# A change to a kernel

A Trainium2 kernel in Tile. Each change is traced through the code before it is run; then its result is given, and at the end why.

## The inputs

From the reference program:

~~~python
kernel_name = 'mk_conv_seq_d2_conv_nchw384_93e2cc'
def setup_inputs(seed: int = 0):
    np.random.seed(seed)
    _w = jnp.asarray
    def _rec_inputs():
        import jax
        import jax.numpy as jnp
        _gk = jax.random.key(seed)
        x = 7.572e-06 + 1 * jax.random.normal(jax.random.fold_in(_gk, 1), (32, 384, 28, 28), jnp.float32)
        return x
    x = _rec_inputs()
    def _L0_conv_setup():
        import jax, jax.numpy as jnp
        import numpy as np
        C = 384
        H = 4 * C
        EPS_LN = 1e-06
        EPS_GRN = 1e-06
        key = jax.random.key(seed)
        ks = jax.random.split(key, 8)
        x = jax.random.normal(ks[0], (32, C, 28, 28), dtype=jnp.float32)
        dw_w = jax.random.normal(ks[1], (C, 1, 7, 7), dtype=jnp.float32) * 0.02
        dw_b = jnp.zeros((C,), dtype=jnp.float32)
        ln_g = jnp.ones((C,), dtype=jnp.float32)
        ln_b = jnp.zeros((C,), dtype=jnp.float32)
        w1 = jax.random.normal(ks[2], (C, H), dtype=jnp.float32) * 0.02
        b1 = jnp.zeros((H,), dtype=jnp.float32)
        grn_g = jnp.zeros((H,), dtype=jnp.float32)
        grn_b = jnp.zeros((H,), dtype=jnp.float32)
        w2 = jax.random.normal(ks[3], (H, C), dtype=jnp.float32) * 0.02
        b2 = jnp.zeros((C,), dtype=jnp.float32)
        return {'x': x, 'dw_w': dw_w, 'dw_b': dw_b, 'ln_g': ln_g, 'ln_b': ln_b, 'w1': w1, 'b1': b1, 'grn_g': grn_g, 'grn_b': grn_b, 'w2': w2, 'b2': b2}
    _L0_conv_all = _L0_conv_setup()
    _L0_conv_in = {k: v for k, v in _L0_conv_all.items() if k in ('dw_w', 'dw_b', 'ln_g', 'ln_b', 'w1', 'b1', 'grn_g', 'grn_b', 'w2', 'b2', )}
    del _L0_conv_all
    def _L1_conv_setup():
        import jax, jax.numpy as jnp
        import numpy as np
        B, C, H, W_SP = (32, 384, 64, 64)
        R = 8
        STD = 0.02
        key = jax.random.key(seed)
        ks = jax.random.split(key, 6)
        return {'x': jax.random.normal(ks[0], (B, C, H, W_SP), dtype=jnp.float32), 'W1': jax.random.normal(ks[1], (R, C), dtype=jnp.float32) * STD, 'W2_1': jax.random.normal(ks[2], (R, C // R), dtype=jnp.float32) * STD, 'W2_2': jax.random.normal(ks[3], (R,), dtype=jnp.float32) * STD, 'W3': jax.random.normal(ks[4], (R, C), dtype=jnp.float32) * STD, 'Wfc': jax.random.normal(ks[5], (C, 3 * R), dtype=jnp.float32) * STD}
    _L1_conv_all = _L1_conv_setup()
    _L1_conv_in = {k: v for k, v in _L1_conv_all.items() if k in ('W1', 'W2_1', 'W2_2', 'W3', 'Wfc', )}
    del _L1_conv_all
    return {
        "x": x,
        "L0_conv_dw_w": _L0_conv_in["dw_w"],
        "L0_conv_dw_b": _L0_conv_in["dw_b"],
        "L0_conv_ln_g": _L0_conv_in["ln_g"],
        "L0_conv_ln_b": _L0_conv_in["ln_b"],
        "L0_conv_w1": _L0_conv_in["w1"],
        "L0_conv_b1": _L0_conv_in["b1"],
        "L0_conv_grn_g": _L0_conv_in["grn_g"],
        "L0_conv_grn_b": _L0_conv_in["grn_b"],
        "L0_conv_w2": _L0_conv_in["w2"],
        "L0_conv_b2": _L0_conv_in["b2"],
        "L1_conv_W1": _L1_conv_in["W1"],
        "L1_conv_W2_1": _L1_conv_in["W2_1"],
        "L1_conv_W2_2": _L1_conv_in["W2_2"],
        "L1_conv_W3": _L1_conv_in["W3"],
        "L1_conv_Wfc": _L1_conv_in["Wfc"],
    }
~~~

## The kernel

This version passes the check below.

~~~python
from contextlib import ExitStack
import concourse.bass as bass
import concourse.tile as tile
from concourse import mybir
from concourse.masks import make_identity
from concourse._compat import with_exitstack
F32 = mybir.dt.float32
AF = mybir.ActivationFunctionType
ALU = mybir.AluOpType
AX = mybir.AxisListType
P = 128
C = 384
CB = C // P
FF = 4 * C
FB = FF // P
HW = 28
NT = HW * HW
NH = NT // 2
RH = HW // 2
R = 8
EPS = 1e-6
RW = 4
NJ = HW // RW
PW = P // RW
XC = 32
TC = 8
YC = 16
NB = P // XC
REACH = 3 * PW
MW = P + 2 * REACH
FL = MW + P
NLAST = XC // YC
FORMS = (
    ("p", None, "2b", "1b", ALU.subtract),
    ("q", None, "1a", "1b", ALU.add),
    ("w", "1b", "0b", "1b", ALU.add),
    ("r", None, "q", "2b", ALU.subtract),
    ("s", None, "r", "2a", ALU.subtract),
    ("t", None, "0b", "q", ALU.add),
    ("u", None, "t", "0a", ALU.add),
    ("v", None, "u", "2a", ALU.subtract),
    ("x", "0a", "v", "w", ALU.subtract),
    ("z", "0b", "v", "2b", ALU.subtract),
)
EARLY = 7
SLOTS = 6
STEPS = (
    ("0b", "+10-11", "G", 1, "-0b+1b"),
    ("0a", "+00", "D", 1, "-1a+0a"),
    ("p", "-20+21", "B", 1, "-2b"),
    ("s", "-02", "E", 1, "+0a"),
    ("r", "+02-20+21", "B", 0, "+2a"),
    ("2a", "-02+20+22", "E", 0, "+2a"),
    ("1a", "+01+20-21", "B", 0, "+0a"),
    ("t", "+00+10-11", "C", 1, "+0b"),
    ("x", "+20", "A", 1, "+2a"),
    ("u", "-00-10-12", "C", 0, "-1a"),
    ("v", "-12-20", "A", 0, "+1a"),
    ("w", "-11+20", "F", 1, "+1a-1b"),
    ("z", "+12", "A", 0, "-1b"),
    ("q", "+00-01-02+10-11", "B", 0, "-0b"),
    ("2b", "+12+20-21-22", "A", 0, "-2b"),
)
NS = len(STEPS)
UPSTEPS = (
    ("x", "+20", "A", 1, (("A", "copy", "2a"),)),
    ("p", "+20-21", "B", 1, (("B", "copy", "2b"),)),
    ("s", "-02", "C", 1, (("C", "copy", "0a"),)),
    ("v", "-12-20", "A", 0, (("A", "sub", "2b"),)),
    ("r", "-02+20-21", "B", 0, (("B", "sub", "2a"),)),
    ("2a", "-02+20+22", "C", 0, (("C", "add", "2a"),)),
    ("w", "-11+20", "A", 0, (("A", "copy", "E"),)),
    ("1a", "-01-20+21", "B", 0, (("B", "rsub", "E"),)),
    ("z", "-12", "D", 1, (("D", "add", "2b"),)),
    ("0b", "-10+11", "A", 0, (("A", "copy", "1b"), ("D", "rsub", "1b"))),
    ("0a", "-00", "B", 0, (("B", "sub", "0a"),)),
    ("t", "+00+10-11", "H", 1, (("H", "add", "E"),)),
    ("q", "-00+01+02-10+11", "A", 0, (("A", "plus", "0b"),)),
    ("u", "+00+10+12", "B", 0, (("B", "minus", "1a"),)),
    ("2b", "-12-20+21+22", "F", 1, (("F", "add", "2b"),)),
)
KT = FB // 3
def terms(text):
    return [
        (1 if text[i] == "+" else -1, int(text[i + 1]), text[i + 2])
        for i in range(0, len(text), 3)
    ]
@with_exitstack
def convnext_gate_kernel(
    ctx: ExitStack,
    tc: tile.TileContext,
    x: bass.AP,
    dw_w: bass.AP,
    cvec: bass.AP,
    w1: bass.AP,
    fvec: bass.AP,
    w2: bass.AP,
    aw: bass.AP,
    w22: bass.AP,
    wfcT: bass.AP,
    out: bass.AP,
):
    nc = tc.nc
    B = x.shape[0]
    N = NJ * B
    const = ctx.enter_context(tc.tile_pool(name="const", bufs=1))
    dram = ctx.enter_context(tc.tile_pool(name="dram", bufs=1, space=bass.MemoryType.DRAM))
    smp = ctx.enter_context(tc.tile_pool(name="smp", bufs=3))
    pss = ctx.enter_context(tc.tile_pool(name="pss", bufs=1, space=bass.MemoryType.PSUM))
    def small(name):
        return pss.tile([P, 512], F32, tag="small", name=name)
    fs = [dram.tile([P, FL], F32, name=f"fs_{cb}") for cb in range(CB)]
    NY = C // YC
    yd = dram.tile([P, NY - NLAST, B, NJ * YC], F32, name="yd")
    u1d = dram.tile([KT, P, NS, P], F32, name="u1d")
    u2d = dram.tile([NS, P, KT * P], F32, name="u2d")
    yl = dram.tile([P, NLAST, B, NJ * YC], F32, name="yl")
    dww = const.tile([P, CB, 49], F32, name="dww")
    nc.sync.dma_start(dww, dw_w.rearrange("(cb p) t -> p cb t", p=P))
    ident = const.tile([P, P], F32, name="ident")
    make_identity(nc, ident)
    cv = const.tile([P, 5, CB], F32, name="cv")
    nc.sync.dma_start(cv, cvec.rearrange("v (cb p) -> p v cb", p=P))
    _, lng_t, lnb_t, b2_t, w21_t = (cv[:, i, :] for i in range(5))
    fv = const.tile([P, 3, FB], F32, name="fv")
    b1_t, gg_t, gb_t = (fv[:, i, :] for i in range(3))
    ones_f = const.tile([P, P], F32, name="ones_f")
    nc.gpsimd.memset(ones_f, 1.0 / FF)
    eps_t = const.tile([P, 1], F32, name="eps_t")
    nc.gpsimd.memset(eps_t, EPS)
    yip = ctx.enter_context(tc.tile_pool(name="yip", bufs=1))
    yis = {}
    with ExitStack() as one:
        tp = one.enter_context(tc.tile_pool(name="tp", bufs=1))
        xip = one.enter_context(tc.tile_pool(name="xip", bufs=4))
        xtp = one.enter_context(tc.tile_pool(name="xtp", bufs=2))
        ufp = one.enter_context(tc.tile_pool(name="ufp", bufs=2))
        ycp = one.enter_context(tc.tile_pool(name="ycp", bufs=2))
        psx = one.enter_context(tc.tile_pool(name="psx", bufs=3, space=bass.MemoryType.PSUM))
        psc = one.enter_context(tc.tile_pool(name="psc", bufs=4, space=bass.MemoryType.PSUM))
        dwb = tp.tile([P, C], F32, name="dwb")
        nc.sync.dma_start(dwb, cvec[0:1, :].broadcast_to([P, C]))
        w1s = tp.tile([P, CB, FF], F32, name="w1s")
        w2s = tp.tile([P, FB, C], F32, name="w2s")
        tab = tp.tile([P, CB, FL], F32, name="tab")
        nc.vector.memset(tab, 0.0)
        t0 = REACH + P - 1 - 3 * PW - 3
        for cb in range(CB):
            nc.vector.tensor_copy(
                tab[:, cb, t0 : t0 + 7 * PW].rearrange("p (y x) -> p y x", x=PW)[:, :, :7],
                dww[:, cb, :].rearrange("p (y x) -> p y x", x=7),
            )
            nc.sync.dma_start(fs[cb], tab[:, cb, :])
        NT2 = 3
        T0 = P - REACH
        tmat = [tp.tile([P, TC, T0 + MW], F32, name=f"tmat_{i}") for i in range(NT2)]
        for t in tmat:
            nc.gpsimd.memset(t[:, :, :T0], 0.0)
        NK = C // TC
        def load_t(s):
            base = fs[s * TC // P]
            c0 = s * TC % P
            nc.sync.dma_start(
                tmat[s % NT2][:, :, T0:],
                bass.AP(
                    tensor=base.tensor,
                    offset=base.offset + c0 * FL,
                    ap=[[1, P], [FL, TC], [1, MW]],
                ),
            )
        NPAD = 2
        xpad = [tp.tile([P, HW, PW], F32, name=f"xpad_{i}") for i in range(NPAD)]
        for t in xpad:
            nc.gpsimd.memset(t[:, :, HW:], 0.0)
        NX = C // XC
        NG = B // NB
        GT = NX * NG
        xis = {}
        def load_x(i):
            k, g = divmod(i, NG)
            t = xis[i] = xip.tile([P, NT], F32, tag="xi", name=f"xi_{i}")
            base = x[g * NB, k * XC : k * XC + 1, :]
            nc.sync.dma_start(
                t,
                bass.AP(
                    tensor=base.tensor,
                    offset=base.offset,
                    ap=[[NT, XC], [C * NT, NB], [1, NT]],
                ),
            )
        def pad_x(i):
            nc.gpsimd.tensor_copy(
                xpad[i % NPAD][:, :, :HW], xis.pop(i).rearrange("p (r w) -> p r w", w=HW)
            )
        def turn_x(i, h, xt):
            g = i % NG
            xv = xt.rearrange("p c (j b) -> p j c b", j=NJ)
            j0, j1 = 4 * h, min(NJ, 4 * h + 4)
            pt = psx.tile([P, 4, P], F32, tag="pt", name=f"pt_{i}_{h}")
            for j in range(j0, j1):
                nc.tensor.transpose(
                    pt[:, j - j0, :],
                    xpad[i % NPAD][:, j * RW : (j + 1) * RW, :].rearrange("p r w -> p (r w)"),
                    ident,
                )
            nc.vector.tensor_copy(
                xv[:, j0:j1, :, g * NB : (g + 1) * NB],
                pt[:, : j1 - j0, :].rearrange("p j (c q) -> p j c q", q=NB),
            )
        def new_xt(k):
            return xtp.tile([P, XC, N], F32, tag="xt", name=f"xt_{k}")
        w1v = w1s.rearrange("p k (t m c) -> p t k m c", m=3, c=P)
        w2v = w2s.rearrange("p (t k) (m c) -> p t k m c", k=3, m=CB)
        def form_w(name, wv, text, dst):
            t = ufp.tile([P, KT, P], F32, tag="uf", name=name)
            for n, (sg, m, k) in enumerate(terms(text)):
                blk = wv[:, :, int(k), m, :]
                if n == 0:
                    nc.gpsimd.tensor_scalar(t, blk, float(sg), None, ALU.mult)
                else:
                    nc.gpsimd.tensor_tensor(t, t, blk, ALU.add if sg > 0 else ALU.subtract)
            nc.sync.dma_start(dst, t)
        for s in range(2):
            load_t(s)
        for i in range(4):
            load_x(i)
        nc.sync.dma_start(w1s, w1.rearrange("(cb p) f -> p cb f", p=P))
        xt = new_xt(0)
        for i in range(NG):
            pad_x(i)
            if i + 4 < GT:
                load_x(i + 4)
            for h in range(2):
                turn_x(i, h, xt)
        nc.sync.dma_start(w2s, w2.rearrange("(fb p) c -> p fb c", p=P))
        nc.sync.dma_start(fv, fvec.rearrange("v (fb p) -> p v fb", p=P))
        SK = XC // TC
        GS = NG // SK
        for s in range(NK):
            k, si = divmod(s, SK)
            if s + 2 < NK:
                load_t(s + 2)
            if si == 0:
                xn = new_xt(k + 1) if k + 1 < NX else None
            if s % 2 == 0:
                kt = s // 2
                yc = ycp.tile([P, B, NJ, YC], F32, tag="yc", name=f"yc_{kt}")
            t = tmat[s % NT2]
            for c2 in range(TC // 2):
                pc = psc.tile([P, 2, 256], F32, tag="pc", name=f"pc_{s}_{c2}")
                for ci in range(2):
                    c = 2 * c2 + ci
                    xc = xt[:, si * TC + c, :]
                    nc.tensor.matmul(pc[:, ci, :N], t[:, c, P : 2 * P], xc, start=True, stop=False)
                    nc.tensor.matmul(
                        pc[:REACH, ci, : N - B], t[:, c, 2 * P :], xc[:, B:], start=False, stop=False
                    )
                    nc.tensor.matmul(
                        pc[:, ci, B:N], t[:, c, :P], xc[:, : N - B], start=False, stop=True
                    )
                cc = s * TC + 2 * c2
                cy = cc % YC
                if c2 % 2:
                    nc.vector.tensor_tensor(
                        yc[:, :, :, cy : cy + 2].rearrange("p b j c -> p c j b"),
                        pc[:, :, :N].rearrange("p c (j b) -> p c j b", j=NJ),
                        dwb[:, cc : cc + 2].unsqueeze(2).unsqueeze(3).to_broadcast([P, 2, NJ, B]),
                        ALU.add,
                    )
                else:
                    for ci in range(2):
                        nc.scalar.activation(
                            yc[:, :, :, cy + ci].rearrange("p b j -> p j b"),
                            pc[:, ci, :N].rearrange("p (j b) -> p j b", j=NJ),
                            AF.Identity,
                            bias=dwb[:, cc + ci : cc + ci + 1],
                            scale=1.0,
                        )
                if xn is not None:
                    g, h = divmod(si * (TC // 2) + c2, 2)
                    i = (k + 1) * NG + g
                    if h == 0:
                        pad_x(i)
                        if i + 4 < GT:
                            load_x(i + 4)
                    turn_x(i, h, xn)
            if s % 2:
                yv = yc.rearrange("p b j c -> p b (j c)")
                if kt < NY - NLAST:
                    nc.sync.dma_start(yd[:, kt], yv)
                else:
                    nc.sync.dma_start(yl[:, kt - (NY - NLAST)], yv)
                    nc.vector.tensor_copy(yis[0][:, kt], yc[:, 0])
                if kt == NY - NLAST - 1:
                    yi = yis[0] = yip.tile([P, NY, NJ, YC], F32, tag="yi", name="yi_0")
                    nc.sync.dma_start(
                        yi[:, : NY - NLAST].rearrange("p k j c -> p k (j c)"), yd[:, :, 0, :]
                    )
            if si == SK - 1:
                xt = xn
            i = s // 2 - 2
            if 0 <= i < NS:
                if s % 2 == 0:
                    form_w(f"u1_{i}", w1v, UPSTEPS[i][1], u1d[:, :, i, :].rearrange("t p c -> p t c"))
                else:
                    form_w(
                        f"u2_{i}", w2v, STEPS[i][1], u2d[i].rearrange("p (t c) -> p t c", c=P)
                    )
    xp = ctx.enter_context(tc.tile_pool(name="xp", bufs=2))
    ynp = ctx.enter_context(tc.tile_pool(name="ynp", bufs=3))
    accp = ctx.enter_context(tc.tile_pool(name="accp", bufs=1))
    yp = ctx.enter_context(tc.tile_pool(name="yp", bufs=2))
    dp = ctx.enter_context(tc.tile_pool(name="dp", bufs=SLOTS))
    up1 = ctx.enter_context(tc.tile_pool(name="up1", bufs=2))
    up2 = ctx.enter_context(tc.tile_pool(name="up2", bufs=6))
    tep = ctx.enter_context(tc.tile_pool(name="tep", bufs=2))
    junkp = ctx.enter_context(tc.tile_pool(name="junkp", bufs=1))
    psz = ctx.enter_context(tc.tile_pool(name="psz", bufs=7, space=bass.MemoryType.PSUM))
    def bank(name):
        return psz.tile([P, 512], F32, tag="pz", name=name)
    gate = const.tile([P, 3, CB, 3 * R], F32, name="gate")
    nc.vector.memset(gate, 0.0)
    awt = const.tile([P, 2, CB, R], F32, name="awt")
    nc.sync.dma_start(awt, aw.rearrange("v (cb p) r -> p v cb r", p=P))
    nc.vector.tensor_scalar(gate[:, 0, :, 0:R], awt[:, 0], 1.0 / NT, None, ALU.mult)
    nc.vector.tensor_copy(gate[:, 2, :, 2 * R : 3 * R], awt[:, 1])
    w22b = const.tile([P, R], F32, name="w22b")
    nc.sync.dma_start(w22b, w22.broadcast_to([P, R]))
    grp = const.tile([P, CB, R], F32, name="grp")
    for cb in range(CB):
        nc.vector.tensor_scalar(grp[:, cb, :], w22b, w21_t[:, cb : cb + 1], None, ALU.mult)
    G = C // R
    grp_a = const.tile([P, CB, R], F32, name="grp_a")
    nc.gpsimd.affine_select(
        out=grp_a, in_=grp, pattern=[[P, CB], [-G, R]], compare_op=ALU.is_ge,
        fill=0.0, base=0, channel_multiplier=1,
    )
    grp_b = const.tile([P, CB, R], F32, name="grp_b")
    nc.gpsimd.affine_select(
        out=grp_b, in_=grp_a, pattern=[[-P, CB], [G, R]], compare_op=ALU.is_ge,
        fill=0.0, base=G - 1, channel_multiplier=-1,
    )
    nc.vector.tensor_copy(gate[:, 1, :, R : 2 * R], grp_b)
    wfc = const.tile([3 * R, C], F32, name="wfc")
    nc.sync.dma_start(wfc, wfcT)
    x_tiles, yts, sts, accs, pts, feats = {}, {}, {}, {}, {}, {}
    ssqs, gscs, gates, ys, ops = {}, {}, {}, {}, {}
    def load_x(b):
        xt = x_tiles[b] = xp.tile([P, CB, NT], F32, tag="x", name=f"x_{b}")
        nc.sync.dma_start(xt, x[b].rearrange("(cb p) n -> p cb n", p=P))
    def load_y(b):
        yi = yis[b] = yip.tile([P, NY, NJ, YC], F32, tag="yi", name=f"yi_{b}")
        yk = yi.rearrange("p k j c -> p k (j c)")
        nc.sync.dma_start(yk[:, : NY - NLAST], yd[:, :, b, :])
        nc.sync.dma_start(yk[:, NY - NLAST :], yl[:, :, b, :])
    def stats(b):
        bs = smp.tile([P, NJ, 6], F32, tag="bs", name=f"bs_{b}")
        mv = sts[b] = smp.tile([P, NJ, 2], F32, tag="mv", name=f"mv_{b}")
        for j in range(NJ):
            nc.vector.bn_stats(bs[:, j, :], yis[b][:, :, j, :])
        for j in range(NJ):
            nc.vector.bn_aggr(mv[:, j, :], bs[:, j, :])
    def std(b):
        mv = sts[b]
        sd = smp.tile([P, NJ], F32, tag="sd", name=f"sd_{b}")
        nc.scalar.activation(sd, mv[:, :, 1], AF.Sqrt, bias=eps_t, scale=1.0)
        rstd = smp.tile([P, NJ], F32, tag="rstd", name=f"rstd_{b}")
        nc.vector.reciprocal(rstd, sd)
        nmr = smp.tile([P, NJ], F32, tag="nmr", name=f"nmr_{b}")
        nc.vector.scalar_tensor_tensor(nmr, mv[:, :, 0], -1.0, rstd, ALU.mult, ALU.mult)
        sts[b] = rstd, nmr
    def turn(b, j):
        rstd, nmr = sts[b]
        h = j // 4
        if j == 0:
            accs[b] = accp.tile([P, CB, NT], F32, tag="acc", name=f"acc_{b}")
        if j % 4 == 0:
            pts[b] = [bank(f"py_{b}_{h}_{cb}") for cb in range(CB)]
        yn = ynp.tile([P, C], F32, tag="yn", name=f"yn_{b}_{j}")
        nc.scalar.activation(
            yn.rearrange("p (k c) -> p k c", c=YC), yis[b][:, :, j, :],
            AF.Identity, bias=nmr[:, j : j + 1], scale=rstd[:, j : j + 1],
        )
        for cb in range(CB):
            nc.tensor.transpose(
                pts[b][cb][:, j % 4 * P : (j % 4 + 1) * P], yn[:, cb * P : (cb + 1) * P], ident
            )
        if j % 4 < 3 and j < NJ - 1:
            return
        for cb in range(CB):
            nc.scalar.activation(
                accs[b][:, cb, h * 4 * RW * HW : (j + 1) * RW * HW].rearrange(
                    "p (r w) -> p r w", w=HW
                ),
                pts[b][cb][:, : (j % 4 + 1) * P]
                .rearrange("p (j q) -> p j q", q=P)[:, :, ::-1]
                .rearrange("p j (r w) -> p j r w", w=PW)[:, :, :, :HW],
                AF.Identity,
                bias=lnb_t[:, cb : cb + 1],
                scale=lng_t[:, cb : cb + 1],
            )
    def forms_up(b):
        acc = accs.pop(b)
        o = feats[b] = {
            f"{k}{'ab'[h]}": acc[:, k, h * NH : (h + 1) * NH] for k in range(CB) for h in range(2)
        }
        af = accp.tile([P, len(FORMS) - 1, NH], F32, tag="af", name=f"af_{b}")
        n = 0
        for name, place, in0, in1, op in FORMS:
            if name == "w":
                d = o[place]
            else:
                d = af[:, n, :]
                n += 1
            nc.gpsimd.tensor_tensor(d, o[in0], o[in1], op)
            o[name] = d
    def run(hooks, key):
        for fn in hooks.get(key, ()):
            fn()
    def gelu(b, f):
        y = ys[b][:, f, :]
        nc.scalar.activation(y, y, AF.Gelu, bias=b1_t[:, f : f + 1], scale=1.0)
    def square(b, f):
        if f == 0:
            ssqs[b] = smp.tile([P, FB], F32, tag="ssq", name=f"ssq_{b}")
        junk = junkp.tile([P, NT], F32, tag="junk", name=f"junk_{b}_{f}")
        nc.scalar.activation(junk, ys[b][:, f, :], AF.Square, accum_out=ssqs[b][:, f : f + 1])
    def up(b):
        o = feats.pop(b)
        ym = ys[b] = yp.tile([P, FB, NT], F32, tag="y", name=f"y_{b}")
        for t in range(KT):
            wt = up1.tile([P, NS, P], F32, tag="u1", name=f"u1_{b}_{t}")
            nc.sync.dma_start(wt, u1d[t])
            banks = {}
            z = {
                f"{m}{'ab'[h]}": ym[:, 3 * t + m, h * NH : (h + 1) * NH]
                for m in range(3)
                for h in range(2)
            }
            z["E"] = tep.tile([P, NH], F32, tag="te", name=f"te_{b}_{t}")
            for i, (opnd, _, bk, first, acts) in enumerate(UPSTEPS):
                if first:
                    banks[bk] = bank(f"ph_{b}_{t}_{bk}")
                nc.tensor.matmul(
                    banks[bk][:, :NH], wt[:, i, :], o[opnd],
                    start=(first == 1), stop=True, skip_group_check=True,
                )
                for src, how, to in acts:
                    p, d = banks[src][:, :NH], z[to]
                    if how == "copy":
                        nc.scalar.activation(d, p, AF.Identity)
                    elif how == "add":
                        nc.vector.tensor_tensor(d, d, p, ALU.add)
                    elif how == "sub":
                        nc.vector.tensor_tensor(d, d, p, ALU.subtract)
                    elif how == "rsub":
                        nc.vector.tensor_tensor(d, p, d, ALU.subtract)
                    elif how == "plus":
                        nc.vector.tensor_tensor(d, p, z["E"], ALU.add)
                    else:
                        nc.vector.tensor_tensor(d, p, z["E"], ALU.subtract)
                if i in (3, 7, 11):
                    m = (i - 3) // 4
                    if t >= 1:
                        gelu(b, 3 * (t - 1) + m)
                    if t >= 2:
                        square(b, 3 * (t - 2) + m)
    def grn(b):
        ssq = ssqs.pop(b)
        gx = smp.tile([P, FB], F32, tag="gx", name=f"gx_{b}")
        nc.scalar.activation(gx, ssq, AF.Sqrt)
        gs = smp.tile([P, 1], F32, tag="gs", name=f"gs_{b}")
        nc.vector.tensor_reduce(gs, gx, AX.X, ALU.add)
        pg = small(f"pg_{b}")
        nc.tensor.matmul(pg[:, 0:1], ones_f, gs, start=True, stop=True)
        ge = smp.tile([P, 1], F32, tag="ge", name=f"ge_{b}")
        nc.vector.tensor_scalar(ge, pg[:, 0:1], EPS, None, ALU.add)
        gr = smp.tile([P, 1], F32, tag="gr", name=f"gr_{b}")
        nc.vector.reciprocal(gr, ge)
        gn = smp.tile([P, FB], F32, tag="gn", name=f"gn_{b}")
        nc.vector.scalar_tensor_tensor(gn, gx, gr, gg_t, ALU.mult, ALU.mult)
        gsc = gscs[b] = smp.tile([P, FB], F32, tag="gsc", name=f"gsc_{b}")
        nc.vector.tensor_scalar(gsc, gn, 1.0, None, ALU.add)
    def scale(b, f):
        y = ys[b][:, f, :]
        nc.scalar.activation(
            y, y, AF.Identity, bias=gb_t[:, f : f + 1], scale=gscs[b][:, f : f + 1]
        )
    def forms(b, n0, n1):
        yv = ys[b].rearrange("p (t k) n -> p t k n", k=3)
        if n0 == 0:
            o = ops[b] = {}
            for k in range(3):
                for h in range(2):
                    o[f"{k}{'ab'[h]}"] = yv[:, :, k, h * NH : (h + 1) * NH]
        o = ops[b]
        for name, place, in0, in1, op in FORMS[n0:n1]:
            if place is None:
                d = dp.tile([P, KT, NH], F32, tag="d", name=f"d_{name}_{b}")
            else:
                d = o[place]
            nc.gpsimd.tensor_tensor(d, o[in0], o[in1], op)
            o[name] = d
    def down(b, hooks):
        xt = x_tiles.pop(b)
        o = ops[b]
        st = smp.tile([P, 2, CB], F32, tag="st", name=f"st_{b}")
        sh = smp.tile([P, CB, 2], F32, tag="sh", name=f"sh_{b}")
        left = {}
        for step in STEPS:
            for _, m, h in terms(step[4]):
                left[m, h] = left.get((m, h), 0) + 1
        made = EARLY
        banks = {}
        for i, (opnd, _, bk, first, reads) in enumerate(STEPS):
            while opnd not in o:
                forms(b, made, made + 1)
                made += 1
            wt = up2.tile([P, KT, P], F32, tag="u2", name=f"u2_{b}_{i}")
            nc.sync.dma_start(wt.rearrange("p t c -> p (t c)"), u2d[i])
            if first:
                banks[bk] = bank(f"pz_{b}_{bk}")
            pz = banks[bk]
            for t in range(KT):
                nc.tensor.matmul(
                    pz[:, :NH],
                    wt[:, t, :],
                    o[opnd][:, t, :],
                    start=(first == 1 and t == 0),
                    stop=(t == KT - 1),
                    skip_group_check=True,
                )
            for sg, m, hn in terms(reads):
                h = "ab".index(hn)
                xh = xt[:, m, h * NH : (h + 1) * NH]
                op = ALU.add if sg > 0 else ALU.subtract
                left[m, hn] -= 1
                if left[m, hn]:
                    nc.vector.tensor_tensor(xh, xh, pz[:, :NH], op)
                    continue
                nc.vector.scalar_tensor_tensor(
                    xh, xh, b2_t[:, m : m + 1], pz[:, :NH], ALU.add, op,
                    accum_out=sh[:, m, h : h + 1],
                )
                if not left[m, "ab"[1 - h]]:
                    nc.vector.tensor_reduce(st[:, 0, m : m + 1], xt[:, m, :], AX.X, ALU.max)
                    nc.vector.tensor_reduce(st[:, 1, m : m + 1], xt[:, m, :], AX.X, ALU.min)
            run(hooks, i)
        ys.pop(b)
        ops.pop(b)
        gates[b] = xt, st, sh
    def gate_store(b):
        xt, st, sh = gates.pop(b)
        pa = small(f"pa_{b}")
        cols = [(0, cb, sh[:, cb, h : h + 1]) for cb in range(CB) for h in range(2)]
        cols += [(v, cb, st[:, v - 1, cb : cb + 1]) for v in (1, 2) for cb in range(CB)]
        for n, (v, cb, col) in enumerate(cols):
            nc.tensor.matmul(
                pa[: 3 * R, 0:1], gate[:, v, cb, :], col,
                start=(n == 0), stop=(n == len(cols) - 1),
            )
        comb = smp.tile([3 * R, 1], F32, tag="comb", name=f"comb_{b}")
        nc.vector.tensor_copy(comb, pa[: 3 * R, 0:1])
        pl = small(f"pl_{b}")
        for cb in range(CB):
            nc.tensor.matmul(
                pl[:, cb : cb + 1], wfc[:, cb * P : (cb + 1) * P], comb, start=True, stop=True
            )
        lg = smp.tile([P, CB], F32, tag="lg", name=f"lg_{b}")
        nc.vector.tensor_copy(lg, pl[:, :CB])
        for cb in range(CB):
            nc.scalar.activation(
                xt[:, cb, :], xt[:, cb, :], AF.Sigmoid, bias=lg[:, cb : cb + 1], scale=1.0
            )
        nc.scalar.dma_start(out[b].rearrange("(cb p) n -> p cb n", p=P), xt)
    def beside(b):
        hooks = {}
        def at(step, fn, *args):
            hooks.setdefault(step, []).append(lambda: fn(*args))
        n = b + 1
        if n < B:
            for m in range(3):
                at(0, gelu, n, FB - 3 + m)
        if b + 2 < B:
            for j in range(NJ):
                at((0, 0, 1, 1, 2, 2, 3)[j], turn, b + 2, j)
            at(3, forms_up, b + 2)
        if b + 3 < B:
            at(3, load_y, b + 3)
        if n < B:
            for i in range(6):
                at(4 + i // 2, square, n, FB - 6 + i)
        if b + 3 < B:
            at(8, stats, b + 3)
            at(8, std, b + 3)
        if n < B:
            at(8, grn, n)
        if b >= 1:
            at(9, gate_store, b - 1)
        if b >= 1 and n < B:
            at(9, load_x, n)
        if n < B:
            for f in range(FB):
                at(10 + f // 3, scale, n, f)
            at(NS - 1, forms, n, 0, EARLY)
        return hooks
    stats(0)
    std(0)
    for j in range(NJ):
        turn(0, j)
    forms_up(0)
    if B > 1:
        load_y(1)
        stats(1)
    up(0)
    for b in range(min(2, B)):
        load_x(b)
    for f in range(FB - 3, FB):
        gelu(0, f)
    if B > 1:
        std(1)
        for j in range(NJ):
            turn(1, j)
        forms_up(1)
    for f in range(FB - 6, FB):
        square(0, f)
    grn(0)
    for f in range(FB):
        scale(0, f)
    forms(0, 0, EARLY)
    if B > 2:
        load_y(2)
        stats(2)
        std(2)
    for b in range(B):
        if b + 1 < B:
            up(b + 1)
        down(b, beside(b))
    gate_store(B - 1)
def kernel(**inputs):
    import numpy as np
    import concourse.bacc as bacc
    from concourse.bass_utils import run_bass_kernel_spmd
    def arr(name):
        return np.asarray(inputs[name])
    x = arr("x")
    B = x.shape[0]
    L0, L1 = "L0_conv_", "L1_conv_"
    arrays = {
        "x": x.reshape(B, C, NT),
        "dw_w": arr(L0 + "dw_w").reshape(C, 49),
        "cvec": np.stack(
            [arr(L0 + n) for n in ("dw_b", "ln_g", "ln_b", "b2")] + [arr(L1 + "W2_1").reshape(C)]
        ),
        "w1": arr(L0 + "w1"),
        "fvec": np.stack([arr(L0 + n) for n in ("b1", "grn_g", "grn_b")]),
        "w2": arr(L0 + "w2"),
        "aw": np.stack([arr(L1 + "W1").T, arr(L1 + "W3").T]),
        "w22": arr(L1 + "W2_2").reshape(1, R),
        "wfcT": arr(L1 + "Wfc").T,
    }
    arrays = {f"in_{k}": np.ascontiguousarray(v) for k, v in arrays.items()}
    nc = bacc.Bacc("TRN2", target_bir_lowering=False, num_devices=1)
    args = [
        nc.dram_tensor(k, v.shape, mybir.dt.from_np(v.dtype), kind="ExternalInput").ap()
        for k, v in arrays.items()
    ]
    args.append(nc.dram_tensor("out_0", (B, C, NT), F32, kind="ExternalOutput").ap())
    with tile.TileContext(nc) as tc:
        convnext_gate_kernel(tc, *args)
    r = run_bass_kernel_spmd(nc, [arrays], core_ids=[0])
    return r.results[0]["out_0"].reshape(B, C, HW, HW)
~~~

## The check

Each version is built for the chip and then run in the instruction-level simulator with its race detector on. The run must end, and the outputs must be finite and agree with the reference within bounds. A version can fail by a data race, a semaphore race, a deadlock, NaN or inf, wrong values, a read of memory that it has not written, or a refusal by the build. The simulator fills memory that was never written with NaN and refuses most reads of bytes that still belong to an earlier tile. Tile gives a tile its slot at its first write; tiles of one tag take their slots in the order in which the code first writes them, while other ready work may be reordered; a deadlock over slots is found when the kernel is built.

## Change 1, to the kernel above

~~~diff
--- before.py
+++ after.py
@@ -245,6 +245,9 @@
             if s % 2 == 0:
                 kt = s // 2
                 yc = ycp.tile([P, B, NJ, YC], F32, tag="yc", name=f"yc_{kt}")
+            if s == NK - 2:
+                warm = smp.tile([P, 1], F32, tag="warm", name="warm", bufs=1)
+                nc.scalar.activation(warm, eps_t, AF.Sqrt)
             t = tmat[s % NT2]
             for c2 in range(TC // 2):
                 pc = psc.tile([P, 2, 256], F32, tag="pc", name=f"pc_{s}_{c2}")
@@ -289,13 +292,19 @@
                 if kt < NY - NLAST:
                     nc.sync.dma_start(yd[:, kt], yv)
                 else:
-                    nc.sync.dma_start(yl[:, kt - (NY - NLAST)], yv)
+                    i = kt - (NY - NLAST)
+                    for j in range(NJ):
+                        nc.vector.bn_stats(bs0[:, j, 1 + i, :], yc[:, 0, j, :])
                     nc.vector.tensor_copy(yis[0][:, kt], yc[:, 0])
+                    nc.sync.dma_start(yl[:, i], yv)
                 if kt == NY - NLAST - 1:
                     yi = yis[0] = yip.tile([P, NY, NJ, YC], F32, tag="yi", name="yi_0")
                     nc.sync.dma_start(
                         yi[:, : NY - NLAST].rearrange("p k j c -> p k (j c)"), yd[:, :, 0, :]
                     )
+                    bs0 = smp.tile([P, NJ, 1 + NLAST, 6], F32, tag="bs0", name="bs0", bufs=1)
+                    for j in range(NJ):
+                        nc.vector.bn_stats(bs0[:, j, 0, :], yi[:, : NY - NLAST, j, :])
             if si == SK - 1:
                 xt = xn
             i = s // 2 - 2
@@ -354,10 +363,13 @@
         nc.sync.dma_start(yk[:, : NY - NLAST], yd[:, :, b, :])
         nc.sync.dma_start(yk[:, NY - NLAST :], yl[:, :, b, :])
     def stats(b):
-        bs = smp.tile([P, NJ, 6], F32, tag="bs", name=f"bs_{b}")
         mv = sts[b] = smp.tile([P, NJ, 2], F32, tag="mv", name=f"mv_{b}")
-        for j in range(NJ):
-            nc.vector.bn_stats(bs[:, j, :], yis[b][:, :, j, :])
+        if b == 0:
+            bs = bs0.rearrange("p j i v -> p j (i v)")
+        else:
+            bs = smp.tile([P, NJ, 6], F32, tag="bs", name=f"bs_{b}")
+            for j in range(NJ):
+                nc.vector.bn_stats(bs[:, j, :], yis[b][:, :, j, :])
         for j in range(NJ):
             nc.vector.bn_aggr(mv[:, j, :], bs[:, j, :])
     def std(b):
@@ -369,17 +381,23 @@
         nmr = smp.tile([P, NJ], F32, tag="nmr", name=f"nmr_{b}")
         nc.vector.scalar_tensor_tensor(nmr, mv[:, :, 0], -1.0, rstd, ALU.mult, ALU.mult)
         sts[b] = rstd, nmr
-    def turn(b, j):
+    def affine(eng, out, in_, mul, add):
+        if eng is nc.vector:
+            eng.tensor_scalar(out, in_, mul, add, ALU.mult, ALU.add)
+        else:
+            eng.activation(out, in_, AF.Identity, bias=add, scale=mul)
+    def turn(b, j, norm=nc.scalar, evac=(nc.scalar,) * CB):
         rstd, nmr = sts[b]
         h = j // 4
         if j == 0:
-            accs[b] = accp.tile([P, CB, NT], F32, tag="acc", name=f"acc_{b}")
+            pool, tag = (xp, "x") if b == 1 else (accp, "acc")
+            accs[b] = pool.tile([P, CB, NT], F32, tag=tag, name=f"acc_{b}")
         if j % 4 == 0:
             pts[b] = [bank(f"py_{b}_{h}_{cb}") for cb in range(CB)]
         yn = ynp.tile([P, C], F32, tag="yn", name=f"yn_{b}_{j}")
-        nc.scalar.activation(
-            yn.rearrange("p (k c) -> p k c", c=YC), yis[b][:, :, j, :],
-            AF.Identity, bias=nmr[:, j : j + 1], scale=rstd[:, j : j + 1],
+        affine(
+            norm, yn.rearrange("p (k c) -> p k c", c=YC), yis[b][:, :, j, :],
+            rstd[:, j : j + 1], nmr[:, j : j + 1],
         )
         for cb in range(CB):
             nc.tensor.transpose(
@@ -388,31 +406,39 @@
         if j % 4 < 3 and j < NJ - 1:
             return
         for cb in range(CB):
-            nc.scalar.activation(
+            affine(
+                evac[cb],
                 accs[b][:, cb, h * 4 * RW * HW : (j + 1) * RW * HW].rearrange(
                     "p (r w) -> p r w", w=HW
                 ),
                 pts[b][cb][:, : (j % 4 + 1) * P]
                 .rearrange("p (j q) -> p j q", q=P)[:, :, ::-1]
                 .rearrange("p j (r w) -> p j r w", w=PW)[:, :, :, :HW],
-                AF.Identity,
-                bias=lnb_t[:, cb : cb + 1],
-                scale=lng_t[:, cb : cb + 1],
-            )
-    def forms_up(b):
+                lng_t[:, cb : cb + 1],
+                lnb_t[:, cb : cb + 1],
+            )
+    def forms_up(b, eng=nc.gpsimd):
         acc = accs.pop(b)
         o = feats[b] = {
             f"{k}{'ab'[h]}": acc[:, k, h * NH : (h + 1) * NH] for k in range(CB) for h in range(2)
         }
-        af = accp.tile([P, len(FORMS) - 1, NH], F32, tag="af", name=f"af_{b}")
+        ns = len(FORMS) - 1
+        if b == 1:
+            aft = [
+                dp.tile([P, KT, NH], F32, tag="d", name=f"af_{b}_{i}") for i in range(-(-ns // KT))
+            ]
+            af = [aft[n // KT][:, n % KT, :] for n in range(ns)]
+        else:
+            aft = accp.tile([P, ns, NH], F32, tag="af", name=f"af_{b}")
+            af = [aft[:, n, :] for n in range(ns)]
         n = 0
         for name, place, in0, in1, op in FORMS:
             if name == "w":
                 d = o[place]
             else:
-                d = af[:, n, :]
+                d = af[n]
                 n += 1
-            nc.gpsimd.tensor_tensor(d, o[in0], o[in1], op)
+            eng.tensor_tensor(d, o[in0], o[in1], op)
             o[name] = d
     def run(hooks, key):
         for fn in hooks.get(key, ()):
@@ -425,7 +451,7 @@
             ssqs[b] = smp.tile([P, FB], F32, tag="ssq", name=f"ssq_{b}")
         junk = junkp.tile([P, NT], F32, tag="junk", name=f"junk_{b}_{f}")
         nc.scalar.activation(junk, ys[b][:, f, :], AF.Square, accum_out=ssqs[b][:, f : f + 1])
-    def up(b):
+    def up(b, hooks, squares=True):
         o = feats.pop(b)
         ym = ys[b] = yp.tile([P, FB, NT], F32, tag="y", name=f"y_{b}")
         for t in range(KT):
@@ -463,8 +489,9 @@
                     m = (i - 3) // 4
                     if t >= 1:
                         gelu(b, 3 * (t - 1) + m)
-                    if t >= 2:
+                    if t >= 2 and squares:
                         square(b, 3 * (t - 2) + m)
+                run(hooks, (t, i))
     def grn(b):
         ssq = ssqs.pop(b)
         gx = smp.tile([P, FB], F32, tag="gx", name=f"gx_{b}")
@@ -481,11 +508,9 @@
         nc.vector.scalar_tensor_tensor(gn, gx, gr, gg_t, ALU.mult, ALU.mult)
         gsc = gscs[b] = smp.tile([P, FB], F32, tag="gsc", name=f"gsc_{b}")
         nc.vector.tensor_scalar(gsc, gn, 1.0, None, ALU.add)
-    def scale(b, f):
+    def scale(b, f, eng=nc.scalar):
         y = ys[b][:, f, :]
-        nc.scalar.activation(
-            y, y, AF.Identity, bias=gb_t[:, f : f + 1], scale=gscs[b][:, f : f + 1]
-        )
+        affine(eng, y, y, gscs[b][:, f : f + 1], gb_t[:, f : f + 1])
     def forms(b, n0, n1):
         yv = ys[b].rearrange("p (t k) n -> p t k n", k=3)
         if n0 == 0:
@@ -551,6 +576,7 @@
         gates[b] = xt, st, sh
     def gate_store(b):
         xt, st, sh = gates.pop(b)
+        ov = out[b].rearrange("(cb p) n -> p cb n", p=P)
         pa = small(f"pa_{b}")
         cols = [(0, cb, sh[:, cb, h : h + 1]) for cb in range(CB) for h in range(2)]
         cols += [(v, cb, st[:, v - 1, cb : cb + 1]) for v in (1, 2) for cb in range(CB)]
@@ -572,12 +598,16 @@
             nc.scalar.activation(
                 xt[:, cb, :], xt[:, cb, :], AF.Sigmoid, bias=lg[:, cb : cb + 1], scale=1.0
             )
-        nc.scalar.dma_start(out[b].rearrange("(cb p) n -> p cb n", p=P), xt)
+            if b == B - 1:
+                nc.sync.dma_start(ov[:, cb, :], xt[:, cb, :])
+        if b < B - 1:
+            nc.scalar.dma_start(ov, xt)
     def beside(b):
         hooks = {}
         def at(step, fn, *args):
             hooks.setdefault(step, []).append(lambda: fn(*args))
         n = b + 1
+        last = n == B - 1
         if n < B:
             for m in range(3):
                 at(0, gelu, n, FB - 3 + m)
@@ -588,53 +618,71 @@
         if b + 3 < B:
             at(3, load_y, b + 3)
         if n < B:
-            for i in range(6):
-                at(4 + i // 2, square, n, FB - 6 + i)
+            f0 = 0 if b == 0 else FB - 6
+            for i in range(f0, FB):
+                at((i - f0) // 3 if last else 4 + (i - f0) // (2 if b else 4), square, n, i)
         if b + 3 < B:
             at(8, stats, b + 3)
             at(8, std, b + 3)
         if n < B:
-            at(8, grn, n)
-        if b >= 1:
+            at(2 if last else 8, grn, n)
+        if b >= 1 and not last:
             at(9, gate_store, b - 1)
         if b >= 1 and n < B:
             at(9, load_x, n)
         if n < B:
             for f in range(FB):
-                at(10 + f // 3, scale, n, f)
-            at(NS - 1, forms, n, 0, EARLY)
+                at((2 if last else 10) + f // 3, scale, n, f)
+            at(6 if last else NS - 1, forms, n, 0, EARLY)
+        if b >= 1 and last:
+            at(7, gate_store, b - 1)
         return hooks
+    def start_hooks():
+        h0, h1 = {}, {}
+        def at(h, t, i, fn, *args):
+            h.setdefault((t, i), []).append(lambda: fn(*args))
+        V, A = nc.vector, nc.scalar
+        if B > 1:
+            at(h0, 0, 8, stats, 1)
+            at(h0, 0, 8, std, 1)
+            for j in range(NJ):
+                at(h0, 1, 1 + 2 * j, turn, 1, j, V)
+            at(h0, 1, NS - 1, forms_up, 1)
+        if B > 2:
+            at(h0, 2, 0, load_y, 2)
+        for m in range(3):
+            at(h1, 0, 1 + 2 * m, gelu, 0, FB - 3 + m)
+        for i in range(6):
+            at(h1, i // 5, (8, 10, 11, 12, 13, 0)[i], square, 0, FB - 6 + i)
+        if B > 2:
+            at(h1, 0, 5, stats, 2)
+        at(h1, 1, 1, grn, 0)
+        if B > 2:
+            at(h1, 1, 1, std, 2)
+        for f in range(FB):
+            at(h1, 1 + (6 + f) // 12, (6 + f) % 12, scale, 0, f, A if f % 2 else V)
+        at(h1, 2, 8, forms, 0, 0, EARLY)
+        return h0, h1
+    h0, h1 = start_hooks()
     stats(0)
     std(0)
     for j in range(NJ):
-        turn(0, j)
-    forms_up(0)
+        turn(0, j, (nc.scalar, nc.vector)[j % 2], (nc.scalar, nc.vector, nc.scalar))
+    forms_up(0, nc.vector)
     if B > 1:
         load_y(1)
-        stats(1)
-    up(0)
+    up(0, h0)
     for b in range(min(2, B)):
         load_x(b)
-    for f in range(FB - 3, FB):
-        gelu(0, f)
     if B > 1:
-        std(1)
-        for j in range(NJ):
-            turn(1, j)
-        forms_up(1)
-    for f in range(FB - 6, FB):
-        square(0, f)
-    grn(0)
-    for f in range(FB):
-        scale(0, f)
-    forms(0, 0, EARLY)
-    if B > 2:
-        load_y(2)
-        stats(2)
-        std(2)
+        up(1, h1, squares=False)
+    else:
+        for fs in h1.values():
+            for fn in fs:
+                fn()
     for b in range(B):
-        if b + 1 < B:
-            up(b + 1)
+        if b >= 1 and b + 1 < B:
+            up(b + 1, {})
         down(b, beside(b))
     gate_store(B - 1)
 def kernel(**inputs):
~~~

### Trace

1. The hunks, in order.
- Conv loop, first: a `warm` tile in `smp`, written by a Sqrt of `eps_t`.
- Conv loop, second: `bs0` [P, 7, 3, 6] in `smp`, three partial `bn_stats` per row block, and the `yl` store moved after the copy.
- `stats`: image 0 aggregates `bs0`; other images are unchanged.
- `affine`, `turn`: engine choice; `acc_1` moves to pool `xp`, tag `x`.
- `forms_up`: `af_1` moves to three `dp` tiles, tag `d`.
- `up`: hooks and a `squares` flag; `scale`: engine choice.
- `gate_store`: per-block stores for the last image.
- `beside`: with `last` true, the squares, `grn`, `scale`, `forms` and `gate_store` change steps.
- `start_hooks`: the prologue is interleaved into `up(0)` and `up(1)`.

2. Is `bs0` filled before it is read? C = 384 and YC = 16, so NY = 24 and NLAST = 2. At s = 43, kt = 21 = NY-NLAST-1, so `yi_0` is loaded and `bn_stats(bs0[:, j, 0, :], yi[:, : NY - NLAST, j, :])` covers 352 elements. At kt = 22 and 23, i = 0 and 1 write groups 1 and 2 from `yc[:, 0, j, :]`, 16 elements each. The `i` is rebound by `i = s // 2 - 2` before its next use. All 18 values per j are written. Whether `bn_aggr` weights groups of unequal count rests on its statistics triples; the printed lines do not show it. The later `tensor_copy` into `yis[0][:, kt]` fills the last two chunks for `turn(0)`.

3. Are the operands of `affine` legal on VectorE? `tensor_scalar(out, in_, mul, add, ALU.mult, ALU.add)` takes two [P, 1] scalars, both F32, and the Trainium skill's VectorE page requires two such scalars to share a dtype. In the evacuation, one tensor input comes from PSUM and the output goes to SBUF. The value is in*mul+add, as in the activation. No fault here.

4. Does `acc_1` in `xp` (bufs=2) block anything? First writes on tag `x` go `acc_1` (in `up(0)`, t = 1), `x_0`, `x_1`. `x_1` needs the slot of `acc_1`, which is free after the last matmul of `up(1)`. `load_x(1)` is written before `up(1)`, and both it and the `u1` loads are on sync. The `u1` loads have another tag and are ready, so they can be placed ahead. `x_1` is first read in `down(1)`. No cycle closes.

5. PSUM banks in `up(0)`: `psz` has 7. After step 1 of t = 1, A and B are live, and `turn(1, 0)` takes three, giving 5; C makes 6. `turn(1, 3)` after step 7 evacuates the three. D comes at step 8, by which time C has had its step 5 drain. The next three at step 9, with A, B, D, make 6; D drains at step 9. H at step 11 fits, A drains at step 12, F at step 14 fits. The second group evacuates after step 13.

6. `dp` in the prologue: SLOTS = 6, KT = 4, ns = 9, so `af_1` takes ceil(9/4) = 3 slots. `forms(0, 0, EARLY)` at (2, 8) of `up(1)` asks for p, q, r, s, t, u, six tiles (w sits in `1b`). p, q and r get slots; s waits for the `af_1` tiles, freed by the matmuls of `up(1)`, which need nothing from `forms(0)`. It resolves.

7. `dp` in `down` is where a hook moved: `at(6 if last else NS - 1, forms, n, 0, EARLY)`. With B = 32, `last` holds for b = 30, n = 31. `run(hooks, i)` ends each step, so image 31's early forms are written after step 6 of `down(30)`. Is any `d` tile of image 30 written later? FORMS indices are p0 q1 w2 r3 s4 t5 u6 v7 x8 z9, and `made = EARLY` = 7. Steps 0 to 7 use 0b, 0a, p, s, r, 2a, 1a, t, all present. Step 8 uses `x`, so `while opnd not in o` makes v and then x. v has `place` None, hence a `d` tile. It is first written after the six tiles of image 31.

8. The slots, counted. On entry to `down(30)`, 30's p, q, r, s, t, u hold all 6. Tag order from there: 31.p, 31.q, 31.r, 31.s, 31.t, 31.u, 30.v. Releases of image 30's tiles:
- p after step 2.
- s after step 3.
- r after step 4 (form s read it already).
- t after step 7 (form u read it already).
- u after step 9 and after form v, `("v", None, "u", "2a", ...)`.
- q after step 13.

Four slots come free without v, and they go to 31.p, 31.q, 31.r, 31.s. 31.t then needs 30.u or 30.q, or one of image 31's own tiles.

9. Can one of those be freed? 30.u has v as a reader, and v stands behind 31.t and 31.u in the tag's order. 30.q is read at step 13; PE matmuls run in program order, and step 8 waits for x, which reads v. Even if the builder placed step 13's matmuls ahead, only q's slot would come, serving 31.t; 31.u would still need another, and 30.u cannot go. Image 31's p, q, r, s are read by `down(31)`, written after all of `down(30)`, whose xt tiles and banks come first. So 31.u waits on 30.u, 30.u on form v, and form v on its slot behind 31.u. That is a closed cycle.

10. Does the old placement avoid it? At NS-1 = 14 the forms come after v, x and z, so v takes an early freed slot and image 31's tiles follow. For every b other than 30 this still holds, so only the last pair is affected, yet it is met in building the whole program.

11. The rest of `last`: gelu 9 to 11 at step 0, squares 6 to 8 at 0 and 9 to 11 at 1, `grn` at 2, scales at 2 to 5, forms at 6. Data order is sound. `gate_store(29)` at 7 precedes `load_x(31)` at 9. For b = 0, squares 0 to 11 at steps 4 to 6 precede `grn` at 8, and `ssqs` is made at f = 0, matching `squares=False`.

12. Weighing. The moved accumulator, banks and prologue close on printed lines; the weighting of unequal groups in `bn_aggr` and the `bufs=1` argument to `tile` are not settled by them. The slot cycle on tag `d` needs no particular timing: 6 slots, 4 releasable, 6 requested ahead of v. The forecast is a deadlock over slots, found while the kernel is built.

Verdict before the run: it deadlocks (chance of passing: 5 in 100).

### Result

The version deadlocked.

~~~text
DeadlockException: Deadlock detected!
Tile u2_31_1_18461 (needed by I-18462, InstDMACopy from kernel.py::545) is waiting for a slot of tag 'u2' of pool 'up2' (bufs=6); all of that tag's slots are held by u2_30_10_18406, u2_30_11_18413, u2_30_12_18423, u2_30_14_18441, u2_30_8_18389, u2_31_0_18452.
Tile d_u_31_18351 (needed by I-18352, InstTensorTensor from kernel.py::527) is waiting for a slot of tag 'd' of pool 'dp' (bufs=6); all of that tag's slots are held by d_p_31_18340, d_q_31_18342, d_r_31_18345, d_s_31_18347, d_t_31_18349, d_u_30_18057.
If the tiles on a line above must be live at the same time, raise bufs= for their tag or give some of them another tag.
  line 717, in kernel: with tile.TileContext(nc) as tc:
~~~

## Trying a fix

Steps 7 to 9 found it: d_u_31 lacks a dp slot, bufs=6 being held by five tiles of image 31 and d_u_30, which the unplaced v of image 30 must read. The up2 line follows. The early forms must stand behind v, made at step 8.

~~~diff
--- before.py
+++ after.py
@@ -634,5 +634,5 @@
             for f in range(FB):
                 at((2 if last else 10) + f // 3, scale, n, f)
-            at(6 if last else NS - 1, forms, n, 0, EARLY)
+            at(8 if last else NS - 1, forms, n, 0, EARLY)
         if b >= 1 and last:
             at(7, gate_store, b - 1)
~~~

Hooks run after a step's forms, so v now precedes image 31's six tiles. It takes one of the four slots freed by p, s, r, t; the rest serve three new tiles, then u, v and q free three more. The form z must pass the waiting forms on GpSimd, as ready work may. Scales still precede the forms. Remaining risk: a fault in the unequal bn_stats groups or the prologue, hidden because the build stopped. Chance of passing: 85 in 100.

The patched version passed the check.

The pass confirms that moving the hook from step 6 to step 8 cures the fault for this check; the patched version was not run on a chip. It adds no other ordering. It gives up writing image 31's early forms ahead of steps 7 and 8. In `beside` taken alone, B = 2 would have `grn` at step 2 pop `ssqs` before the squares at step 3; B = 32 never meets it.

## Why change 1 failed

The deciding rule is the check's own statement: tiles of one tag are first written in the order in which the code writes them. A tile that waits for a slot must therefore not stand ahead of the tile of its tag whose form frees that slot, unless another slot of the tag can come free. Before the change the early forms were hooked at `NS - 1`, after forms v, x and z of the current image, and that placement protected these lines.

On a chip. The build stops while the instructions are being ordered, so no program exists and nothing reaches a chip.

The trace in hindsight. The forecast was right, and steps 7 to 9 decided it. Step 8's "Four slots come free without v" and step 12's "4 releasable" are false: five came free, since `d_t_31` holds a slot and `d_q_30` does not appear among the holders. Step 13's matmuls were evidently placed ahead; `u2_30_13` is also absent. So step 9's "PE matmuls run in program order" is false as a bar to freeing q: the builder may order ready matmuls otherwise than the code writes them. Step 9 had covered that case, "31.u still would need another", and that is the printed state. The first result left open the unequal counts in `bn_aggr`; they stand in the patched version, whose pass settles them for this check.

To carry over. When a change makes the next image's tiles earlier on a shared tag, list that tag's first writes in code order. Check whether a tile that now stands behind them must be written before a slot that those tiles need can be freed.
